# Gated cross-attention block with a top-4 mixture-of-experts feed-forward layer

A Trainium2 kernel in raw Bass, and a series of changes to it. Each change is traced through the code, then its result is given.

The kernel first runs cross-attention over pairs of batches: `run` peels the first and last pair and loops over the rest, with SP, pool, act, DVE and PE each on its own instruction queue. Every hand-over between queues is a counting semaphore, and `Uses` turns the n-th use of a PSUM bank into the value to wait for. Inside `run` DVE also picks four experts per token; afterwards it groups the picks into tiles of 128 slots per expert, and builds `t_end`, `tile_tab` and the gather and scatter indices. For each tile, pool gathers rows, PE multiplies them by weights from the four-buffer `w_ring`, act and DVE apply the gated activation, and pool adds the weighted rows into `out`. SP refills a `w_ring` buffer once `o_full` shows that the expert held there has no tile left.

## The inputs

The reference program's inputs, by name, type and shape:

~~~text
x: float32 [32, 100, 512]
ctx_1024: float32 [32, 361, 256]
g_xattn: float32 [1]
g_ffn: float32 [1]
L0_xattn_Wq: float32 [512, 2048]
L0_xattn_Wk: float32 [256, 2048]
L0_xattn_Wv: float32 [256, 2048]
L0_xattn_Wo: float32 [2048, 512]
L0_xattn_gq: float32 [128]
L0_xattn_gk: float32 [128]
L0_ffn_gate_w: float32 [32, 512]
L0_ffn_gate_b: float32 [32]
L0_ffn_w_gate: float32 [32, 512, 256]
L0_ffn_b_gate: float32 [32, 256]
L0_ffn_w_up: float32 [32, 512, 256]
L0_ffn_b_up: float32 [32, 256]
L0_ffn_w_down: float32 [32, 256, 512]
L0_ffn_b_down: float32 [32, 512]
~~~

## The kernel

This version passes the check below. Parts that the changes do not touch are left out, as marked.

~~~python
from contextlib import ExitStack
import concourse.bass as bass
from concourse import mybir
from concourse.bass import ds
fp32 = mybir.dt.float32
bf16 = mybir.dt.bfloat16
i32 = mybir.dt.int32
u32 = mybir.dt.uint32
ALU = mybir.AluOpType
ACT = mybir.ActivationFunctionType
X = mybir.AxisListType.X
class Uses:
    def __init__(self, per_pair, pairs):
        self.per_pair, self.pairs, self.count, self.pair = per_pair, pairs, 0, None
    def take(self):
        self.count += 1
        return self.count
    def at(self, use):
        return use if self.pair is None else use + (self.pair - 1) * self.per_pair
    def enter_loop(self, pair):
        self.pair, self.entered = pair, self.count
    def leave_loop(self):
        assert self.count - self.entered == self.per_pair
        self.count += self.per_pair * (self.pairs - 3)
        self.pair = None
def wait_for(eng, sem, value):
    if not isinstance(value, int) or value > 0:
        eng.wait_ge(sem, value)
def flamingo_block(nc, x, ctx, g_xattn, g_ffn, wq, wk, wv, wo, gq, gk,
                   gate_w, gate_b, w_gate, b_gate, w_up, b_up, w_down, b_down, out):
    B, SQ, DM = x.shape
    SK, DC = ctx.shape[1:]
    D = gq.shape[0]
    H = wq.shape[1] // D
    E, _, F = w_gate.shape
    TOPK = 4
    EPS = 1e-5
    PAIRS = B // 2
    GH = 4
    NG = H // GH
    UNITS = 2 * NG
    MC, CC = DM // 128, DC // 128
    KT = -(-SK // 128)
    KROWS = [min(128, SK - 128 * t) for t in range(KT)]
    ctxstack = ExitStack()
    with ctxstack as outer:
        def sem(name):
            return outer.enter_context(nc.semaphore(name))
        def keep(name, shape, dt=fp32):
            return outer.enter_context(nc.sbuf_tensor(name, shape, dt))
        bias_dram = nc.dram_tensor("bias_parts", (E, 3, 2 * F + DM), bf16, kind="Internal").ap()
        xn2_dram = nc.dram_tensor("xn2_rows", (B * SQ, DM), fp32, kind="Internal").ap()
# ... lines 53 to 62 left out
        def sb(name, shape, dt=fp32):
            return attn.enter_context(nc.sbuf_tensor(name, shape, dt))
# ... lines 65 to 109 left out
        NT = -(-(B * SQ * TOPK + E * 127) // 128)
        NT += NT % 2
        NB = 4
        EW = MC * 2 * F + (F // 128) * DM
        FC = F // 128
        moe = ExitStack()
        def sm(name, shape, dt=fp32):
            return moe.enter_context(nc.sbuf_tensor(name, shape, dt))
        w_ring = sm("w_ring", [128, NB, EW])
        b_rows = sm("b_rows", [3, E, 2 * F + DM], bf16)
        ones3 = sm("ones3", [3, 128], bf16)
        t_end_i = sm("t_end_i", [SQ, E], i32)
        tile_tab = sm("tile_tab", [1, 2, NT], i32)
        slot_w = sm("slot_w", [128, NT])
# ... lines 124 to 128 left out
        def sr(name, shape, dt=fp32):
            return routing.enter_context(nc.sbuf_tensor(name, shape, dt))
# ... lines 131 to 157 left out
        n_t = sr("n_t", [SQ, E])
        t_end = sr("t_end", [SQ, E])
        shift = sr("shift", [SQ, E])
        place = sr("place", [SQ, B, E])
# ... lines 162 to 170 left out
        NH = 3
# ... lines 172 to 180 left out
        def st(name, shape, dt=fp32):
            return tiles.enter_context(nc.sbuf_tensor(name, shape, dt))
# ... lines 183 to 193 left out
        def ps(name, shape):
            return outer.enter_context(nc.psum_tensor(name, shape, fp32))
# ... lines 196 to 201 left out
        HOT_SUM_STEP = 2 + TOPK + TOPK - 1
# ... lines 203 to 238 left out
        xn2_ready = sem("xn2_ready")
        x1_stored = [sem(f"x1_stored{r}") for r in range(2)]
        xn2_stored = [sem(f"xn2_stored{r}") for r in range(2)]
        logits_ready = sem("logits_ready")
        best_ready = sem("best_ready")
# ... lines 244 to 270 left out
        hT_drained = sem("hT_drained")
        o_full = sem("o_full")
        o_drained = sem("o_drained")
        pool_turns = sem("pool_turns")
        dve_turns = sem("dve_turns")
        sp_turns = sem("sp_turns")
        added = sem("added")
        ACT_USES = UNITS * (GH + KT + CC) + 2 * NG
        DVE_USES = UNITS + 2 * 3 + NG + 2 * CC + 2
        class Span:
            def __init__(self, pair, prev, cur, nxt):
                self.pair, self.prev, self.cur, self.nxt = pair, prev, cur, nxt
            def unit(self, k):
                return self.prev if k < 0 else self.cur
            def batch(self, r):
                return self.prev if r < 0 else (self.cur if r < 2 else self.nxt)
        def run(eng, steps, uses=()):
            for l in range(UNITS):
                steps(Span(0, False, True, True), l)
            with eng.Fori(1, PAIRS - 1) as pair:
                for u in uses:
                    u.enter_loop(pair)
                for l in range(UNITS):
                    steps(Span(pair, True, True, True), l)
            for u in uses:
                u.leave_loop()
            for l in range(UNITS):
                steps(Span(PAIRS - 1, True, True, False), l)
            for l in range(NG + 1):
                steps(Span(PAIRS, True, False, False), l)
        def rows(dram, batch):
            return dram[ds(batch, 1), :, :].rearrange("o s d -> (o s) d")
        def ctx_rows_in(eng, batch, slot):
            full = SK // 128
            src = rows(ctx, batch)
            eng.dma_start(ctx_in[:, slot, 0:full, :],
                          src[0:full * 128, :].rearrange("(t p) c -> p t c", p=128)).then_inc(ctx_loaded[slot], 16)
            eng.dma_start(ctx_in[0:KROWS[-1], slot, full, :], src[full * 128:SK, :]).then_inc(ctx_loaded[slot], 16)
        def attention_stored(eng):
            for r in range(2):
                eng.wait_ge(x1_stored[r], 16 * PAIRS)
                eng.wait_ge(xn2_stored[r], 16 * PAIRS)
        block = outer.enter_context(nc.Block())
        def expert_tiles(eng, stage):
            stage(0, 0, (True, False, True))
            stage(1, 1, (True, True, True))
            with eng.Fori(1, NT // 2 - 1) as q:
                for r in range(2):
                    stage(2 * q + r, r, (True, True, True))
            stage(NT - 2, 0, (True, True, True))
            stage(NT - 1, 1, (True, True, False))
            stage(NT, 0, (False, True, False))
        @block.sync
        def _(sp):
# ... lines 325 to 331 left out
            def steps(s, l):
# ... lines 333 to 350 left out
                for at, rel in ((2, -1), (6, 0)):
                    if l == at and s.batch(rel):
                        sp.wait_ge(bn_ready[1], 2 * p + rel + 1)
                        sp.dma_start(rows(out, 2 * p + rel), x1[:, rel % 2, :]).then_inc(x1_stored[rel % 2], 16)
                for at, rel in ((3, -1), (7, 0)):
                    if l == at and s.batch(rel):
                        sp.wait_ge(xn2_ready, 2 * p + rel + 1)
                        sp.dma_start(xn2_dram[ds((2 * p + rel) * SQ, SQ), :], xn2[:, rel % 2, :])\
                          .then_inc(xn2_stored[rel % 2], 16)
            run(sp, steps)
            sp.wait_ge(top_ready, 2 * B)
            attention_stored(sp)
            for part, src in ((slice(0, F), b_gate), (slice(F, 2 * F), b_up), (slice(2 * F, 2 * F + DM), b_down)):
                sp.dma_start(b_nat[:, part], src).then_inc(bias_loaded, 16)
            def load_expert(e, buf):
                gu = w_ring[:, buf, 0:MC * 2 * F].rearrange("p (c n) -> p c n", c=MC)
                sp.dma_start(gu[:, :, 0:F], w_gate[ds(e, 1), :, :].rearrange("o (c p) n -> p (o c) n", p=128))\
                  .then_inc(w_loaded, 16)
                sp.dma_start(gu[:, :, F:2 * F], w_up[ds(e, 1), :, :].rearrange("o (c p) n -> p (o c) n", p=128))\
                  .then_inc(w_loaded, 16)
                sp.dma_start(w_ring[:, buf, MC * 2 * F:EW].rearrange("p (c n) -> p c n", c=FC),
                             w_down[ds(e, 1), :, :].rearrange("o (c p) n -> p (o c) n", p=128)).then_inc(w_loaded, 16)
                sp.wait_ge(w_loaded, 48 * (e + 1))
                sp.sem_inc(sp_turns, 1)
            for e in range(NB):
                load_expert(e, e)
                if e == 0:
                    sp.wait_ge(bias_step, 5)
                    sp.dma_start(bias_dram, b_part[:]).then_inc(bias_stored, 16)
                    sp.wait_ge(bias_stored, 16)
                    sp.dma_start(b_rows[:], bias_dram.rearrange("e s n -> s e n")).then_inc(rows_loaded, 16)
            sp.sem_inc(o_full, 1)
            sp.wait_ge(table_ready, 1)
            with sp.Fori(1, E // NB) as q:
                for j in range(NB):
                    done = sp.value_load(t_end_i[0:1, ds(q * NB + (j - NB), 1)], min_val=1, max_val=NT + 1)
                    sp.wait_ge(o_full, done)
                    load_expert(q * NB + j, j)
            sp.wait_ge(added, 16 * NT)
        @block.gpsimd
        def _(pool):
            pool.dma_start(gq_col[:], gq.rearrange("(p o) -> p o", o=1)).then_inc(small_loaded, 16)
            pool.dma_start(gk_col[:], gk.rearrange("(p o) -> p o", o=1)).then_inc(small_loaded, 16)
            pool.dma_start(gx_row[:, 0:1], g_xattn.partition_broadcast(128)).then_inc(small_loaded, 16)
            pool.dma_start(gx_row[:, 1:2], g_ffn.partition_broadcast(128)).then_inc(small_loaded, 16)
# ... lines 396 to 398 left out
            pool.memset(minus_half[:], -0.5).then_inc(consts_ready, 1)
            pool.memset(minus_one[:], -1.0).then_inc(consts_ready, 1)
            pool.memset(ones_col[:], 1.0).then_inc(consts_ready, 1)
            pool.memset(ctxT[:, :, :, SK:], 0.0).then_inc(consts_ready, 1)
            pool.wait_ge(consts_ready, 5)
            pool.affine_select(out=ident[:], in_=ident[:], compare_op=ALU.not_equal, fill=1.0, base=0,
                               pattern=[[-1, 128]], channel_multiplier=1).then_inc(consts_ready, 1)
            def norm_root(kind, batch, r):
                pool.wait_ge(mv_ready[kind], batch + 1)
                pool.sem_inc(pool_turns, 1)
                pool.tensor_scalar(ln_var[:, kind, r, :], ln_mv[:, kind, r, 1:2], EPS, None, ALU.add)\
                    .then_inc(var_ready[kind], 1)
                pool.wait_ge(var_ready[kind], batch + 1)
                pool.tensor_tensor(ln_rstd[:, kind, r, :], ln_var[:, kind, r, :], minus_half[0:SQ, 0:1], ALU.pow)\
                    .then_inc(rstd_ready[kind], 1)
            def query_root(n, g):
                pool.wait_ge(qse_ready, n)
                pool.tensor_tensor(rq[:, g, :, :].rearrange("p h r -> p (h r)"), q_se[:],
                                   minus_half[0:SQ, 0:2 * GH], ALU.pow).then_inc(rq_ready, 1)
            for r in range(2):
                norm_root(0, r, r)
            query_root(1, 0)
            def steps(s, l):
                p = s.pair
                n = UNITS * p + l
                if s.cur:
                    pool.wait_ge(kss_ready, n + 1)
                    pool.sem_inc(pool_turns, 1)
                    pool.tensor_scalar(k_se[:], k_ss[:], D * EPS, None, ALU.add).then_inc(kse_ready, 1)
                    pool.wait_ge(kse_ready, n + 1)
                    pool.tensor_tensor(rk[:].rearrange("p t h -> p (t h)"), k_se[:].rearrange("p t h -> p (t h)"),
                                       minus_half[:, 0:KT * GH], ALU.pow).then_inc(rk_ready, 1)
                if l == 7 and s.nxt:
                    query_root(NG * p + 5, 0)
                if l in (0, 1, 2) and s.cur:
                    query_root(NG * p + l + 2, l + 1)
                for at, rel in ((2, -1), (6, 0)):
# ... lines 436 to 443 left out
                        pool.wait_ge(exp_done, GH * u + 2 * hp + 2)
                        pool.tensor_tensor(p_inv[:, 2 * hp:2 * hp + 2], p_sum[:, 2 * hp:2 * hp + 2],
                                           minus_one[0:SQ, 0:2], ALU.pow).then_inc(pinv_ready, 1)
                        pool.wait_ge(pinv_ready, 2 * u + hp + 1)
                        pr = probs[:, 2 * hp:2 * hp + 2, :]
                        pool.tensor_tensor(pr, pr, p_inv[:, 2 * hp:2 * hp + 2].unsqueeze(2)
                                           .broadcast_to([SQ, 2, SK]), ALU.mult).then_inc(probs_ready, 1)
            run(pool, steps)
            pool.wait_ge(top_ready, 2 * B)
            attention_stored(pool)
            pool.iota(iota_e_i[:], pattern=[[1, E]], base=0, channel_multiplier=0).then_inc(moe_consts, 1)
            pool.iota(iota_l_i[:], pattern=[[1, 128]], base=0, channel_multiplier=0).then_inc(moe_consts, 1)
            pool.iota(iota_t_i[:], pattern=[[1, NT]], base=0, channel_multiplier=0).then_inc(moe_consts, 1)
            pool.iota(token_i[:], pattern=[[SQ, B]], base=1, channel_multiplier=1).then_inc(moe_consts, 1)
            pool.memset(before[:], 1.0).then_inc(moe_consts, 1)
            pool.memset(ones_sq[:], 1.0).then_inc(moe_consts, 1)
            pool.memset(ones_eb[:], 1.0).then_inc(moe_consts, 1)
            pool.memset(ones3[:], 1.0).then_inc(moe_consts, 1)
            pool.wait_ge(moe_consts, 8)
# ... lines 463 to 466 left out
            pool.wait_ge(bias_step, 1)
            pool.tensor_tensor(b_rest[:, 0, :], b_nat[:], b_part[:, 0, :], ALU.subtract).then_inc(bias_step, 1)
            pool.wait_ge(bias_step, 2)
            pool.tensor_copy(b_part[:, 1, :], b_rest[:, 0, :]).then_inc(bias_step, 1)
            pool.wait_ge(bias_step, 3)
            pool.tensor_tensor(b_rest[:, 1, :], b_rest[:, 0, :], b_part[:, 1, :], ALU.subtract).then_inc(bias_step, 1)
            pool.wait_ge(bias_step, 4)
            pool.tensor_copy(b_part[:, 2, :], b_rest[:, 1, :]).then_inc(bias_step, 1)
            pool.wait_ge(table_ready, 1)
            def gather(j, r):
                wait_for(pool, xT_full, j - 1)
                pool.tensor_copy(gather_now[:, r, :], gather_i[:, ds(j, 1)]).then_inc(idx_copied, 1)
                pool.wait_ge(idx_copied, j + 1)
                pool.sem_inc(pool_turns, 1)
                pool.indirect_dma_start(out=x_tile[:, r, :], out_offset=None, in_=xn2_dram,
                                        in_offset=bass.IndirectOffsetOnAxis(ap=gather_now[:, r, :], axis=0))\
                    .then_inc(x_gathered[r], 16)
            def add_rows(j, r):
                pool.tensor_copy(scatter_now[:, r, :], scatter_i[:, ds(j, 1)]).then_inc(sidx_copied, 1)
                pool.wait_ge(sidx_copied, j + 1)
                pool.wait_ge(o_drained, j + 1)
                wait_for(pool, added, 16 * j)
                pool.sem_inc(pool_turns, 1)
                pool.indirect_dma_start(out=out.rearrange("b s d -> (b s) d"),
                                        out_offset=bass.IndirectOffsetOnAxis(ap=scatter_now[:, r, :], axis=0),
                                        in_=o_tile[:, r, :], in_offset=None, bounds_check=B * SQ - 1,
                                        oob_is_err=False, compute_op=ALU.add).then_inc(added, 16)
            gather(0, 0)
            gather(1, 1)
# ... lines 496 to 508 left out
        def _(act):
# ... lines 510 to 512 left out
            act.wait_ge(scalars_ready, 4)
            uses = Uses(ACT_USES, PAIRS)
            def drain(dst, src, width, scale=None):
                u = uses.take()
                act.wait_ge(act_full, uses.at(u))
                bank = act_bank[u % 2]
                act.activation(dst, src(bank), ACT.Copy, **({} if scale is None else {"scale": scale}))\
                   .then_inc(act_drained, 1)
            def drain_queries(g, t):
                u = uses.take()
                act.wait_ge(act_full, uses.at(u))
                bank = act_bank[u % 2]
                h = GH * g + 2 * t
                act.activation(qT[:, h:h + 2, :, :].rearrange("p h r q -> p (h r q)"), bank[:, 0:4 * SQ], ACT.Copy,
                               scale=gqk[:, 0:1])
                act.activation(q_sq[:, 2 * t:2 * t + 2, :].rearrange("p h q -> p (h q)"), bank[:, 0:4 * SQ],
                               ACT.Square).then_inc(act_drained, 1)
# ... lines 530 to 535 left out
                def drain_probs(t):
                    drain(pT[0:KROWS[t], t, :], lambda bank: bank[0:KROWS[t], 0:GH * SQ], GH * SQ)
                def drain_keys(h):
                    drain(kT[:, h, :], lambda bank: bank[:, 0:SK], SK)
                def drain_mix(c):
                    drain(mixT[:, c, :], lambda bank: bank[:, 0:GH * SQ], GH * SQ)
                def exponentials(hp):
                    u, g, r = n - 1, (l - 1) % NG, (l - 1) % UNITS // NG
                    act.wait_ge(sbias_ready, 2 * u + hp + 1)
                    for j in range(2):
                        h = 2 * hp + j
                        act.activation(probs[:, h, :], ps_s[0:SQ, j, 0:SK], ACT.Exp,
                                       bias=s_bias[:, hp, j:j + 1], scale=rq[:, g, h, r:r + 1],
                                       accum_out=p_sum[:, h:h + 1]).then_inc(exp_done, 1)
# ... lines 550 to 579 left out
            def values(m, j):
                k, b = m // B, m % B
                act.wait_ge(hots_ready, 2 * m + 2)
                wait_for(act, map_step, m - NH + 1)
                act.activation(hot_val[:, j, 0, :], hot_hi[:, j, :], ACT.Copy, scale=token_1[0:SQ, b:b + 1])\
                   .then_inc(vals_ready, 1)
                act.activation(hot_val[:, j, 1, :], hot_hi[:, j, :], ACT.Copy, scale=weight[:, b, k:k + 1])\
                   .then_inc(vals_ready, 1)
# ... lines 588 to 590 left out
            def stage(j, r, has):
                if has[1]:
                    act.wait_ge(hT_full, j)
                    act.activation(hidT[:, 1 - r, :, :].rearrange("p c n -> p (c n)"), ps_hT[:, 0:F], ACT.Copy)\
                       .then_inc(hT_drained, 1)
                if has[2]:
                    act.wait_ge(xT_full, j + 2)
                    act.activation(xT_tile[:, 1 - r, :, :].rearrange("p c n -> p (c n)"), ps_xT[:, 0:DM], ACT.Copy)\
                       .then_inc(xT_drained, 1)
                if has[0]:
                    act.wait_ge(g_ready, j + 1)
                    act.activation(sig[:, r, :], g_min[:, r, :], ACT.Sigmoid, scale=1.702).then_inc(sig_ready, 1)
                if has[1]:
                    act.wait_ge(o_full, j + 1)
                    wait_for(act, added, 16 * (j - 2))
                    act.activation(o_tile[:, 1 - r, :], ps_o[1 - r][:], ACT.Copy, scale=slot_w[:, ds(j - 1, 1)])\
                       .then_inc(o_drained, 1)
            act.wait_ge(xT_full, 1)
            act.activation(xT_tile[:, 0, :, :].rearrange("p c n -> p (c n)"), ps_xT[:, 0:DM], ACT.Copy)\
               .then_inc(xT_drained, 1)
            expert_tiles(act, stage)
        @block.vector
        def _(dve):
            dve.wait_ge(small_loaded, 16 * 5)
            dve.tensor_scalar(gqk[:], gq_col[:], gk_col[:, 0:1], None, ALU.mult).then_inc(scalars_ready, 1)
            dve.wait_ge(scalars_ready, 3)
            dve.tensor_scalar(gqk[:], gqk[:], float(D) ** 0.5, None, ALU.mult).then_inc(scalars_ready, 1)
            dve.wait_ge(scalars_ready, 4)
            uses = Uses(DVE_USES, PAIRS)
            def next_full():
                u = uses.take()
                dve.wait_ge(dve_full, uses.at(u))
            def norm_stats(kind, batch, r, src):
                dve.bn_stats(ln_stats[:, kind, r, :], src).then_inc(bn_ready[kind], 1)
                dve.wait_ge(bn_ready[kind], batch + 1)
                dve.sem_inc(dve_turns, 1)
                dve.bn_aggr(ln_mv[:, kind, r, :], ln_stats[:, kind, r, :]).then_inc(mv_ready[kind], 1)
            def normalise(kind, batch, r, dst, src, done):
                dve.wait_ge(rstd_ready[kind], batch + 1)
                dve.tensor_scalar(dst, src, ln_mv[:, kind, r, 0:1], ln_rstd[:, kind, r, 0:1],
                                  ALU.subtract, ALU.mult).then_inc(done, 1)
            def drain_ctxT(slot):
                for c in range(CC):
                    next_full()
                    dve.tensor_copy(ctxT[:, slot, c, 0:SK], ps_dve[:, 0:SK]).then_inc(dve_drained, 1)
            def drain_xT(r):
                next_full()
                dve.tensor_copy(xT[:, :, r, :], ps_dve[:, 0:MC * SQ].rearrange("p (c q) -> p c q", c=MC))\
                   .then_inc(dve_drained, 1)
            def drain_query_sums(group):
                next_full()
                wait_for(dve, rq_ready, group)
                dve.tensor_copy(q_ss[:], ps_dve[0:SQ, 0:2 * GH]).then_inc(dve_drained, 1)
                dve.wait_ge(dve_drained, uses.at(uses.count))
                dve.tensor_scalar(q_se[:], q_ss[:], D * EPS, None, ALU.add).then_inc(qse_ready, 1)
            next_full()
            dve.tensor_copy(gwT[:].rearrange("p c e -> p (c e)"), ps_dve[:, 0:MC * E]).then_inc(dve_drained, 1)
# ... lines 648 to 655 left out
            def steps(s, l):
                p = s.pair
                n = UNITS * p + l
                def maxima(hp):
                    u, g, r = n - 1, (l - 1) % NG, (l - 1) % UNITS // NG
                    dve.wait_ge(s_full, 2 * u + hp + 1)
                    dve.tensor_reduce(s_max[:, hp, :], ps_s[0:SQ, :, 0:SK], X, ALU.max).then_inc(smax_ready, 1)
                    dve.wait_ge(smax_ready, 2 * u + hp + 1)
                    dve.scalar_tensor_tensor(s_bias[:, hp, :], s_max[:, hp, :], -1.0,
                                             rq[:, g, 2 * hp:2 * hp + 2, r], ALU.mult, ALU.mult)\
                       .then_inc(sbias_ready, 1)
                if s.cur:
                    dve.wait_ge(ksq_ready, n + 1)
                    dve.tensor_reduce(k_ss[:], kn[:, l % 2, :, :, :], X, ALU.add).then_inc(kss_ready, 1)
                if (l == 7 and s.nxt) or (l in (0, 1, 2) and s.cur):
                    drain_query_sums(NG * p + (l + 1) % UNITS if l < 7 else NG * (p + 1))
# ... lines 672 to 674 left out
                for at, rel in ((2, -1), (6, 0)):
                    if l == at and s.batch(rel):
                        b, r = 2 * p + rel, rel % 2
                        next_full()
                        dve.wait_ge(xres_loaded[r], 16 * (p + rel // 2 + 1))
                        wait_for(dve, x1_stored[r], 16 * (p + rel // 2))
                        dve.scalar_tensor_tensor(x1[:, r, :], ps_dve[0:SQ, :], tanh_x[0:SQ, 0:1], x_res[:, r, :],
                                                 ALU.mult, ALU.add).then_inc(dve_drained, 1)
                        dve.wait_ge(dve_drained, uses.at(uses.count))
                        norm_stats(1, b, r, x1[:, r, :])
# ... lines 685 to 687 left out
                        dve.tensor_copy(xn2T[:].rearrange("p c q -> p (c q)"), ps_dve[:, 0:MC * SQ])\
                           .then_inc(dve_drained, 1)
                for at, rel in ((0, -2), (4, -1)):
                    if l == at and s.batch(rel):
                        b, r = 2 * p + rel, rel % 2
                        next_full()
                        dve.tensor_tensor(logits[:, r, :], ps_dve[0:SQ, 0:E], gate_bias[:], ALU.add)\
                           .then_inc(dve_drained, 1)
                        dve.wait_ge(dve_drained, uses.at(uses.count))
                        dve.sem_inc(dve_turns, 1)
                        dve.max(best[:], logits[:, r, :]).then_inc(best_ready, 1)
                        dve.wait_ge(best_ready, 2 * b + 1)
                        dve.sem_inc(dve_turns, 1)
                        dve.max_index(best_index[:], best[:], logits[:, r, :]).then_inc(best_ready, 1)
                        dve.tensor_copy(top_value[:, ds(b, 1), :].rearrange("p o k -> p (o k)"), best[:, 0:TOPK])\
                           .then_inc(top_ready, 1)
                        dve.wait_ge(best_ready, 2 * b + 2)
                        dve.tensor_copy(top_index[:, ds(b, 1), :].rearrange("p o k -> p (o k)"), best_index[:, 0:TOPK])\
                           .then_inc(top_ready, 1)
                for at, r in ((4, 0), (5, 1)):
                    if l == at and s.nxt:
                        drain_xT(r)
# ... lines 710 to 722 left out
                for at, rel in ((2, -1), (6, 0)):
                    if l == at and s.batch(rel):
                        r = rel % 2
                        wait_for(dve, xn2_stored[r], 16 * (p + rel // 2))
                        normalise(1, 2 * p + rel, r, xn2[:, r, :], x1[:, r, :], xn2_ready)
                if (l == 3 and s.cur) or (l == 7 and s.nxt):
# ... lines 729 to 734 left out
                    dve.tensor_copy(oT[:, GH * g:GH * g + GH, :].rearrange("p h q -> p (h q)"),
                                    ps_dve[:, 0:GH * SQ]).then_inc(dve_drained, 1)
            run(dve, steps, [uses])
            step = [0]
            def then(ins):
                step[0] += 1
                ins.then_inc(picks_done, 1)
                dve.wait_ge(picks_done, step[0])
            dve.wait_ge(top_ready, 2 * B)
            attention_stored(dve)
            then(dve.tensor_copy(chosen[:], top_index[:]))
            then(dve.tensor_tensor(v_gap[:], top_value[:],
                                   top_value[:, :, 0:1].broadcast_to([SQ, B, TOPK]), ALU.subtract))
            dve.wait_ge(moe_consts, 9)
            dve.tensor_copy(iota_e[:], iota_e_i[:]).then_inc(moe_floats, 1)
            dve.tensor_copy(iota_l[:], iota_l_i[:]).then_inc(moe_floats, 1)
            dve.tensor_copy(iota_t[:], iota_t_i[:]).then_inc(moe_floats, 1)
            dve.tensor_copy(token_1[:], token_i[:]).then_inc(moe_floats, 1)
            dve.wait_ge(moe_floats, 4)
            for k in range(TOPK):
                then(dve.tensor_tensor(hot[:, k, :, :], iota_e[0:SQ, :].unsqueeze(1).broadcast_to([SQ, B, E]),
                                       chosen[:, :, k:k + 1].broadcast_to([SQ, B, E]), ALU.is_equal))
            then(dve.tensor_tensor(hot_sum[:], hot[:, 0, :, :], hot[:, 1, :, :], ALU.add))
            then(dve.tensor_tensor(hot_sum[:], hot_sum[:], hot[:, 2, :, :], ALU.add))
            then(dve.tensor_tensor(hot_sum[:], hot_sum[:], hot[:, 3, :, :], ALU.add))
            assert step[0] == HOT_SUM_STEP
            dve.wait_ge(gaps_exp, 1)
            then(dve.tensor_reduce(v_sum[:], v_exp[:], X, ALU.add))
            then(dve.reciprocal(v_inv[:], v_sum[:]))
            then(dve.scalar_tensor_tensor(weight[:], v_exp[:], tanh_f[0:SQ, 0:1],
# ... lines 765 to 767 left out
            then(dve.tensor_tensor_scan(run_sum[:].rearrange("p e b -> p (e b)"),
                                        ones_eb[:].rearrange("p e b -> p (e b)"),
                                        count[:].rearrange("p e b -> p (e b)"), 0.0, ALU.mult, ALU.add))
            then(dve.tensor_tensor(count[:], run_sum[:], count[:], ALU.subtract))
            then(dve.tensor_tensor(n_e[:], run_sum[:, :, B - 1], count[:, :, 0], ALU.subtract))
            then(dve.tensor_scalar(n_e_i[:], n_e[:], 127.0, None, ALU.add))
            then(dve.tensor_scalar(n_t_i[:], n_e_i[:], 7, None, ALU.arith_shift_right))
            then(dve.tensor_copy(n_t[:], n_t_i[:]))
            then(dve.tensor_tensor_scan(t_end[:], ones_eb[:, :, 0], n_t[:], 0.0, ALU.mult, ALU.add))
            then(dve.tensor_tensor(shift[:], t_end[:], n_t[:], ALU.subtract))
            then(dve.scalar_tensor_tensor(shift[:], shift[:], 128.0, count[:, :, 0], ALU.mult, ALU.subtract))
            then(dve.tensor_tensor(count[:], count[:], shift[:].unsqueeze(2).broadcast_to([SQ, E, B]), ALU.add))
            then(dve.tensor_tensor(place[:], ps_rank.rearrange("p (b e) -> p b e", b=B),
                                   count[:].rearrange("p e b -> p b e"), ALU.add))
            for k in range(TOPK):
                then(dve.tensor_tensor(hot_place[:, k, :, :], hot[:, k, :, :], place[:], ALU.mult))
            then(dve.tensor_reduce(slot_f[:], hot_place, X, ALU.add))
            then(dve.tensor_copy(slot_i[:], slot_f[:]))
            then(dve.tensor_scalar(slot_hi_i[:], slot_i[:], 7, None, ALU.arith_shift_right))
            then(dve.tensor_scalar(slot_lo_i[:], slot_i[:], 127, None, ALU.bitwise_and))
            then(dve.tensor_copy(slot_hi[:], slot_hi_i[:]))
            then(dve.tensor_copy(slot_lo[:], slot_lo_i[:]))
            for m in range(TOPK * B):
                k, b, j = m // B, m % B, m % NH
                wait_for(dve, map_step, m - NH + 1)
                dve.tensor_scalar(hot_lo[:, j, :], iota_l[0:SQ, :], slot_lo[:, k, b:b + 1], None, ALU.is_equal)\
                   .then_inc(hots_ready, 1)
                dve.tensor_scalar(hot_hi[:, j, :], iota_t[0:SQ, :], slot_hi[:, k, b:b + 1], None, ALU.is_equal)\
                   .then_inc(hots_ready, 1)
            then(dve.tensor_tensor(tile_cmp, t_end[0:1, :].unsqueeze(1).broadcast_to([1, NT, E]),
                                   iota_t[0:1, :].unsqueeze(2).broadcast_to([1, NT, E]), ALU.is_le))
            then(dve.tensor_reduce(tile_e[:], tile_cmp, X, ALU.add))
            then(dve.tensor_scalar(tile_tab[:, 0, :], tile_e[:], float(E - 1), None, ALU.min))
            then(dve.tensor_scalar(tile_b[:], tile_tab[:, 0, :], NB - 1, None, ALU.bitwise_and))
            then(dve.tensor_copy(tile_b_f[:], tile_b[:]))
            then(dve.tensor_scalar(tile_tab[:, 1, :], tile_b_f[:], float(EW), None, ALU.mult))
            then(dve.tensor_scalar(t_end_i[:], t_end[:], 1.0, None, ALU.add))
            dve.wait_ge(map_step, TOPK * B)
            then(dve.tensor_copy(slot_tok[:], ps_map[:, 0:NT]))
            then(dve.tensor_copy(slot_w[:], ps_map[:, NT:2 * NT]))
            then(dve.tensor_scalar(gather_i[:], slot_tok[:], -1.0, 0.0, ALU.add, ALU.max))
            then(dve.tensor_scalar(pad_far[:], slot_tok[:], 0.0, float(2 ** 20), ALU.is_equal, ALU.mult))
            then(dve.scalar_tensor_tensor(slot_tok[:], slot_tok[:], -1.0, pad_far[:], ALU.add, ALU.add))
            dve.tensor_copy(scatter_i[:], slot_tok[:]).then_inc(table_ready, 1)
            def stage(j, r, has):
                if not has[0]:
                    return
                dve.wait_ge(gu_full, j + 1)
                dve.tensor_scalar(g_min[:, r, :], ps_gu[:, r, 0:F], 7.0, None, ALU.min).then_inc(g_ready, 1)
                dve.tensor_scalar(u_min[:, r, :], ps_gu[:, r, F:2 * F], 1.0, 8.0, ALU.add, ALU.min)\
                   .then_inc(gu_drained, 1)
                dve.wait_ge(sig_ready, j + 1)
                dve.tensor_tensor(glu[:, r, :], g_min[:, r, :], sig[:, r, :], ALU.mult).then_inc(glu_ready, 1)
                dve.wait_ge(glu_ready, j + 1)
                dve.wait_ge(gu_drained, j + 1)
                dve.scalar_tensor_tensor(hid[:, r, :], u_min[:, r, :], -6.0, glu[:, r, :], ALU.max, ALU.mult)\
                   .then_inc(hid_ready, 1)
            expert_tiles(dve, stage)
        @block.tensor
        def _(pe):
            mm = nc.tensor.matmul
            acts, dves = Uses(ACT_USES, PAIRS), Uses(DVE_USES, PAIRS)
            def act_use():
                u = acts.take()
                wait_for(pe, act_drained, acts.at(u - 2))
                return act_bank[u % 2]
            def dve_use():
                u = dves.take()
                wait_for(pe, dve_drained, dves.at(u - 1))
                return ps_dve
            def transpose(dst, src, size):
                return nc.tensor.transpose(dst, src, ident[0:size, 0:size])
            def transpose_ctx(slot, batch_of_slot):
                pe.wait_ge(ctx_loaded[slot], 32 * (batch_of_slot + 1))
                for c in range(CC):
                    bank = dve_use()
                    for t in range(KT):
                        rows_ = KROWS[t]
                        last = transpose(bank[:, 128 * t:128 * t + rows_],
                                         ctx_in[0:rows_, slot, t, 128 * c:128 * c + 128], rows_)
                    last.then_inc(dve_full, 1)
            def transpose_x(r, batch):
                pe.wait_ge(xn_ready, batch + 1)
                bank = dve_use()
                for c in range(MC):
                    last = transpose(bank[:, SQ * c:SQ * c + SQ], xn[:, r, 128 * c:128 * c + 128], SQ)
                last.then_inc(dve_full, 1)
# ... lines 855 to 863 left out
            def query_sums():
                pe.wait_ge(act_drained, acts.at(query_uses[-1]))
                bank = dve_use()
                for h in range(GH):
                    for r in range(2):
                        last = mm(bank[0:SQ, 2 * h + r:2 * h + r + 1], q_sq[:, h, SQ * r:SQ * r + SQ], ones_col[:],
                                  start=True, stop=True)
                last.then_inc(dve_full, 1)
# ... lines 872 to 898 left out
                def raw_keys(t):
                    slot, g = l // NG, l % NG
                    for c in range(CC):
                        last = mm(ps_k[:, t, :], ctxT[:, slot, c, 128 * t:128 * t + 128],
                                  wk_sb[:, c, GH * D * g:GH * D * (g + 1)], start=(c == 0), stop=(c == CC - 1))
                    if t == KT - 1:
                        last.then_inc(k_full, 1)
                def transpose_probs(t):
                    bank = act_use()
                    for h in range(GH):
                        last = transpose(bank[0:KROWS[t], SQ * h:SQ * h + SQ],
                                         probs[:, h, 128 * t:128 * t + KROWS[t]], SQ)
                    last.then_inc(act_full, 1)
                    pT_uses.append(acts.count)
                def transpose_keys(h):
                    bank = act_use()
                    for t in range(KT):
                        last = transpose(bank[:, 128 * t:128 * t + KROWS[t]], kn[0:KROWS[t], (l - 1) % 2, t, h, :],
                                         KROWS[t])
                    last.then_inc(act_full, 1)
                    kT_uses.append(acts.count)
# ... lines 920 to 928 left out
                def mix_context(c):
                    bank = act_use()
                    for t in range(KT):
                        last = mm(bank[:, 0:GH * SQ], ctx_in[0:KROWS[t], old_slot, t, 128 * c:128 * c + 128],
                                  pT[0:KROWS[t], t, :], start=(t == 0), stop=(t == KT - 1))
                    last.then_inc(act_full, 1)
                    mix_uses.append(acts.count)
# ... lines 936 to 1023 left out
            def transpose_tile(j, r):
                pe.wait_ge(x_gathered[r], 16 * (j // 2 + 1) if isinstance(j, int) else 8 * (j - r) + 16)
                wait_for(pe, xT_drained, j)
                for c in range(MC):
                    last = transpose(ps_xT[:, 128 * c:128 * c + 128], x_tile[:, r, 128 * c:128 * c + 128], 128)
                last.then_inc(xT_full, 1)
            wr = w_ring[:].rearrange("p b w -> p (b w)")
            br = b_rows[:].rearrange("s e n -> s (e n)")
            def stage(j, r, has):
                if has[0]:
                    e = pe.value_load(tile_tab[0:1, 0, ds(j, 1)], min_val=0, max_val=E - 1)
                    w = pe.value_load(tile_tab[0:1, 1, ds(j, 1)], min_val=0, max_val=(NB - 1) * EW)
                    pe.wait_ge(w_loaded, 48 * e + 48)
                    pe.wait_ge(xT_drained, j + 1)
                    wait_for(pe, gu_drained, j - 1)
                    mm(ps_gu[:, r, :], ones3[:], br[:, ds(e * (2 * F + DM), 2 * F)], start=True, stop=False)
                    for c in range(MC):
                        last = mm(ps_gu[:, r, :], xT_tile[:, r, c, :], wr[:, ds(w + c * 2 * F, 2 * F)],
                                  start=False, stop=(c == MC - 1))
                    last.then_inc(gu_full, 1)
                if has[1]:
                    pe.wait_ge(hid_ready, j)
                    wait_for(pe, hT_drained, j - 1)
                    for c in range(FC):
                        last = transpose(ps_hT[:, 128 * c:128 * c + 128], hid[:, 1 - r, 128 * c:128 * c + 128], 128)
                    last.then_inc(hT_full, 1)
                if has[2]:
                    transpose_tile(j + 1, 1 - r)
                if has[1]:
                    eb = pe.value_load(tile_tab[0:1, 0, ds(j - 1, 1)], min_val=0, max_val=E - 1)
                    wb = pe.value_load(tile_tab[0:1, 1, ds(j - 1, 1)], min_val=0, max_val=(NB - 1) * EW)
                    pe.wait_ge(hT_drained, j)
                    wait_for(pe, o_drained, j - 2)
                    mm(ps_o[1 - r][:], ones3[:], br[:, ds(eb * (2 * F + DM) + 2 * F, DM)], start=True, stop=False)
                    for c in range(FC):
                        last = mm(ps_o[1 - r][:], hidT[:, 1 - r, c, :], wr[:, ds(wb + MC * 2 * F + c * DM, DM)],
                                  start=False, stop=(c == FC - 1))
                    last.then_inc(o_full, 1)
            pe.wait_ge(table_ready, 1)
            pe.wait_ge(rows_loaded, 16)
            transpose_tile(0, 0)
            expert_tiles(pe, stage)
NAMES = ["x", "ctx_1024", "g_xattn", "g_ffn", "L0_xattn_Wq", "L0_xattn_Wk", "L0_xattn_Wv", "L0_xattn_Wo",
         "L0_xattn_gq", "L0_xattn_gk", "L0_ffn_gate_w", "L0_ffn_gate_b", "L0_ffn_w_gate", "L0_ffn_b_gate",
         "L0_ffn_w_up", "L0_ffn_b_up", "L0_ffn_w_down", "L0_ffn_b_down"]
def kernel(**inputs):
# ... lines 1070 to 1074 left out
    for name in NAMES:
        a = np.ascontiguousarray(inputs[name])
        arrays[f"in_{name}"] = a
        args.append(nc.dram_tensor(f"in_{name}", a.shape, mybir.dt.from_np(a.dtype), kind="ExternalInput").ap())
    shape = inputs["x"].shape
    args.append(nc.dram_tensor("out", shape, fp32, kind="ExternalOutput").ap())
# ... lines 1081 to 1084 left out
~~~

## The check

Each version is built for the chip and then run in the instruction-level simulator with its race detector on. The run must end, and the outputs must be finite and agree with the reference within bounds. A version can fail by a data race (a PSUM bank conflict among them), a semaphore race, a deadlock, NaN or inf, wrong values, a read of memory that it has not written, or a refusal by the build. The simulator fills memory that was never written with NaN and refuses most reads of bytes that still belong to an earlier tile.

## Change 1, to the kernel above

~~~diff
--- before.py
+++ after.py
@@ -379,11 +379,10 @@
                     sp.dma_start(bias_dram, b_part[:]).then_inc(bias_stored, 16)
                     sp.wait_ge(bias_stored, 16)
                     sp.dma_start(b_rows[:], bias_dram.rearrange("e s n -> s e n")).then_inc(rows_loaded, 16)
-            sp.sem_inc(o_full, 1)
             sp.wait_ge(table_ready, 1)
             with sp.Fori(1, E // NB) as q:
                 for j in range(NB):
-                    done = sp.value_load(t_end_i[0:1, ds(q * NB + (j - NB), 1)], min_val=1, max_val=NT + 1)
+                    done = sp.value_load(t_end_i[0:1, ds(q * NB + (j - NB), 1)], min_val=0, max_val=NT)
                     sp.wait_ge(o_full, done)
                     load_expert(q * NB + j, j)
             sp.wait_ge(added, 16 * NT)
@@ -405,7 +404,6 @@
                                pattern=[[-1, 128]], channel_multiplier=1).then_inc(consts_ready, 1)
             def norm_root(kind, batch, r):
                 pool.wait_ge(mv_ready[kind], batch + 1)
-                pool.sem_inc(pool_turns, 1)
                 pool.tensor_scalar(ln_var[:, kind, r, :], ln_mv[:, kind, r, 1:2], EPS, None, ALU.add)\
                     .then_inc(var_ready[kind], 1)
                 pool.wait_ge(var_ready[kind], batch + 1)
@@ -423,7 +421,6 @@
                 n = UNITS * p + l
                 if s.cur:
                     pool.wait_ge(kss_ready, n + 1)
-                    pool.sem_inc(pool_turns, 1)
                     pool.tensor_scalar(k_se[:], k_ss[:], D * EPS, None, ALU.add).then_inc(kse_ready, 1)
                     pool.wait_ge(kse_ready, n + 1)
                     pool.tensor_tensor(rk[:].rearrange("p t h -> p (t h)"), k_se[:].rearrange("p t h -> p (t h)"),
@@ -601,7 +598,7 @@
                     act.wait_ge(g_ready, j + 1)
                     act.activation(sig[:, r, :], g_min[:, r, :], ACT.Sigmoid, scale=1.702).then_inc(sig_ready, 1)
                 if has[1]:
-                    act.wait_ge(o_full, j + 1)
+                    act.wait_ge(o_full, j)
                     wait_for(act, added, 16 * (j - 2))
                     act.activation(o_tile[:, 1 - r, :], ps_o[1 - r][:], ACT.Copy, scale=slot_w[:, ds(j - 1, 1)])\
                        .then_inc(o_drained, 1)
@@ -801,7 +798,7 @@
             then(dve.tensor_scalar(tile_b[:], tile_tab[:, 0, :], NB - 1, None, ALU.bitwise_and))
             then(dve.tensor_copy(tile_b_f[:], tile_b[:]))
             then(dve.tensor_scalar(tile_tab[:, 1, :], tile_b_f[:], float(EW), None, ALU.mult))
-            then(dve.tensor_scalar(t_end_i[:], t_end[:], 1.0, None, ALU.add))
+            then(dve.tensor_copy(t_end_i[:], t_end[:]))
             dve.wait_ge(map_step, TOPK * B)
             then(dve.tensor_copy(slot_tok[:], ps_map[:, 0:NT]))
             then(dve.tensor_copy(slot_w[:], ps_map[:, NT:2 * NT]))
~~~

The change drops the `sp.sem_inc(o_full, 1)` offset, takes one off the values act and SP wait for on `o_full` and off `t_end_i`, and removes two `pool_turns` increments. Two things are to be checked: whether `sp.wait_ge(o_full, done)` is valid for every value of `t_end_i` and protects `w_ring` until its last read, and whether both pool `tensor_scalar` calls stay ordered behind `mv_ready` and `kss_ready`.

PE's `stage` closes its second `has[1]` part with `last.then_inc(o_full, 1)`, once for each `j` from 1 to `NT`. With no offset, `o_full` equals `j` when tile `j - 1` is in `ps_o[1 - r]`, which is what act now waits for. SP's `done` is `t_end` of the expert `NB` earlier, the last tenant of that buffer. Its final tile, if it has any, has index `t_end - 1` and raises `o_full` to `t_end`. The Trainium skill's TensorE page says matmuls finish in program order, so every read of that buffer precedes the increment. Padding tiles use expert `E - 1`, which is never replaced. `NT` is rounded up from all picks plus 127 slots per expert, so `t_end` is at most `NT`, the declared maximum. If `t_end` is 0 the wait is met at once; `wait_for(pe, o_drained, j - 2)` already passes a run-time 0 at `j` = 2.

`bn_aggr` writes `ln_mv` and raises `mv_ready[kind]`; the `tensor_reduce` into `k_ss` raises `kss_ready`. Pool's waits for `batch + 1` and `n + 1` still stand directly before the two `tensor_scalar` calls. The removed increments waited for nothing, so both reads stay ordered.

Verdict: it passes the check.

Result: the version passed the check.

## Change 2, to the kernel above

~~~diff
--- before.py
+++ after.py
@@ -383,7 +383,7 @@
             sp.wait_ge(table_ready, 1)
             with sp.Fori(1, E // NB) as q:
                 for j in range(NB):
-                    done = sp.value_load(t_end_i[0:1, ds(q * NB + (j - NB), 1)], min_val=1, max_val=NT + 1)
+                    done = sp.value_load(t_end_i[0:1, ds(q * NB + (j - NB), 1)], min_val=0, max_val=NT)
                     sp.wait_ge(o_full, done)
                     load_expert(q * NB + j, j)
             sp.wait_ge(added, 16 * NT)
@@ -405,7 +405,6 @@
                                pattern=[[-1, 128]], channel_multiplier=1).then_inc(consts_ready, 1)
             def norm_root(kind, batch, r):
                 pool.wait_ge(mv_ready[kind], batch + 1)
-                pool.sem_inc(pool_turns, 1)
                 pool.tensor_scalar(ln_var[:, kind, r, :], ln_mv[:, kind, r, 1:2], EPS, None, ALU.add)\
                     .then_inc(var_ready[kind], 1)
                 pool.wait_ge(var_ready[kind], batch + 1)
~~~

The change declares the value loaded from `t_end_i` to lie between 0 and `NT` instead of 1 and `NT + 1`, and removes the `pool_turns` increment in `norm_root`. Two things are to be checked: whether every `t_end_i` entry that SP loads lies within the declared range, and whether `tensor_scalar` in `norm_root` still reads `ln_mv` only after `mv_ready` reaches its value.

SP's loop runs `q` from 1 to `E // NB - 1` with `j` from 0 to 3, so the index `q * NB + (j - NB)` runs from 0 to `E - 5`. Each entry is `t_end` plus 1.0, so it is at least 1. Up to index `E - 5`, `t_end` sums `(n_e + 127) >> 7` over at most `E - 4` experts, which share at most N = `B * SQ * TOPK` picks. Hence `t_end` is at most (N + (`E` - 4) * 127) / 128. `NT` is at least (N + `E` * 127) / 128, which is 508 / 128, or 3.97, larger. As integers, `t_end` is at most `NT - 4` and the loaded value at most `NT - 3`. Every load lies within 0 to `NT`, and `sp.sem_inc(o_full, 1)` still matches the plus one.

For `norm_root`, `bn_aggr` on DVE writes `ln_mv` and raises `mv_ready[kind]` on completion. `pool.wait_ge(mv_ready[kind], batch + 1)` still precedes `tensor_scalar` on the pool queue. The removed increment waited for nothing, so the read stays behind its writer.

Verdict: it passes the check.

Result: the version passed the check.

## Change 3, on top of change 2

~~~diff
--- before.py
+++ after.py
@@ -379,7 +379,6 @@
                     sp.dma_start(bias_dram, b_part[:]).then_inc(bias_stored, 16)
                     sp.wait_ge(bias_stored, 16)
                     sp.dma_start(b_rows[:], bias_dram.rearrange("e s n -> s e n")).then_inc(rows_loaded, 16)
-            sp.sem_inc(o_full, 1)
             sp.wait_ge(table_ready, 1)
             with sp.Fori(1, E // NB) as q:
                 for j in range(NB):
@@ -405,6 +404,7 @@
                                pattern=[[-1, 128]], channel_multiplier=1).then_inc(consts_ready, 1)
             def norm_root(kind, batch, r):
                 pool.wait_ge(mv_ready[kind], batch + 1)
+                pool.sem_inc(pool_turns, 1)
                 pool.tensor_scalar(ln_var[:, kind, r, :], ln_mv[:, kind, r, 1:2], EPS, None, ALU.add)\
                     .then_inc(var_ready[kind], 1)
                 pool.wait_ge(var_ready[kind], batch + 1)
~~~

The change removes `sp.sem_inc(o_full, 1)` and restores the `pool_turns` increment in `norm_root`, leaving the waits on `o_full` and the computation of `t_end_i` as they were. Two things are to be checked: whether `o_full` reaches the `j + 1` that act's `stage` waits for at every `j`, and whether `o_full` reaches each `done` that SP loads from `t_end_i`.

PE raises `o_full` once per `stage` with `has[1]`, so after its stage `j` the count is `j`. In the version it starts from, SP's `sem_inc` supplied one more, and act's `act.wait_ge(o_full, j + 1)` still counts on it. At `j` = 1 act drains `ps_hT`, which makes `hT_drained` 1, drains `ps_xT`, computes `sig`, and then waits for `o_full` >= 2. PE's stage 1 has brought it to 1.

The second increment stands at the end of PE's stage 2, behind `pe.wait_ge(hT_drained, j)` with `j` = 2. The second increment of `hT_drained` is in act's stage 2, which act's queue reaches only after the wait on `o_full`. Act needs PE's second output tile, and PE needs act's second `hidT` drain: the circle is closed, with both counts at 1.

SP's `done` is still `t_end` plus one, so it too asks for one tile beyond the old tenant's last. That is a second mismatch, but act stops at the first output tile at the latest, whatever the table holds. With `o_full` fixed at 1, any `done` above 1 stays unmet.

Verdict: it deadlocks.

Result: the version deadlocked.

~~~text
DeadlockException: Deadlock detected!
simulate(): machine quiescent with 7 timeline(s) still parked — deadlock:
  Core 0: ACT waits for PE, PE waits for ACT.
  The program has branches, so an instruction said to be still to come may never run.
  Core 0: ACT is stuck at I-2511 (Activation, kernel.py:605): o_full (Sem178) is 1 and must be >= 2. PE I-7102 (Matmult, kernel.py:1058) would add 1, but comes 6 instructions after I-7078, where PE is stuck; 4 more instructions would add to it.
  Core 0: PE is stuck at I-7078 (RegisterAlu, just before kernel.py:1056): hT_drained (Sem177) is 1 and must be >= 2. ACT I-2520 (Activation, kernel.py:593) would add 1, but comes 4 instructions after I-2511, where ACT is stuck; 4 more instructions would add to it.
[cut]
~~~
